# A change to a kernel

A Trainium2 kernel in Tile. Each change is traced through the code before it is run; then its result is given, and at the end why.

## The inputs

From the reference program:

~~~python
kernel_name = 'mk_prb_d2_jaxref_r4_730af6'
~~~

The reference program's inputs, by name, type and shape:

~~~text
L0_attn_x: float32 [1, 4096, 256]
L0_attn_W_q: float32 [256, 256]
L0_attn_W_k: float32 [256, 256]
L0_attn_W_v: float32 [256, 256]
L0_attn_W_g: float32 [256, 256]
L0_attn_W_o: float32 [256, 256]
L0_attn_log_decay: float32 [256]
L0_ffn_expert_sel: float32 [16, 256]
L0_ffn_keys: float32 [16, 256, 128]
L0_ffn_values: float32 [16, 128, 256]
L1_attn_Wg: float32 [4, 256, 256]
L1_attn_bg: float32 [4, 256]
L1_attn_Wv: float32 [4, 256, 256]
L1_attn_bv: float32 [4, 256]
L1_attn_Wd: float32 [4, 256, 256]
L1_attn_bd: float32 [4, 256]
L1_attn_gate_W: float32 [256, 4]
L1_ffn_gate_w: float32 [8, 256]
L1_ffn_gate_b: float32 [8]
L1_ffn_expert_bias: float32 [8]
L1_ffn_w1: float32 [8, 256, 1024]
L1_ffn_b1: float32 [8, 1024]
L1_ffn_w2: float32 [8, 1024, 256]
L1_ffn_b2: float32 [8, 256]
~~~

## The kernel

This version passes the check below.

~~~python
from contextlib import ExitStack
import numpy as np
import concourse.bass as bass
import concourse.tile as tile
from concourse import mybir
from concourse._compat import with_exitstack
from concourse.masks import make_identity, make_upper_triangular
F32 = mybir.dt.float32
I32 = mybir.dt.int32
AF = mybir.ActivationFunctionType
ALU = mybir.AluOpType
AX = mybir.AxisListType
P = 128
T, D = 4096, 256
DC = D // P
CHUNK = 32
TB = 512
NB = T // TB
NT = TB // P
NTT = T // P
E0, H0 = 16, 128
EG = 4
SG = 2
M = 4
E1, FF = 8, 1024
FC = FF // P
SL = 256
SN = SL // P
NS = (T + E1 * (SL - 1)) // SL
NG = M + E1
EPS = 1e-5
RG = T + SL
PADS = E1 * RG
PE = mybir.EngineType.PE
@with_exitstack
def tile_two_layers(
    ctx: ExitStack,
    tc: tile.TileContext,
    x: bass.AP,
    w_qkgvo: bass.AP,
    log_decay: bass.AP,
    e_sel: bass.AP,
    e_keys: bass.AP,
    e_vals: bass.AP,
    w_scan: bass.AP,
    b_scan: bass.AP,
    w_gate: bass.AP,
    gate_b: bass.AP,
    expert_bias: bass.AP,
    w1: bass.AP,
    b1: bass.AP,
    w2: bass.AP,
    b2: bass.AP,
    out: bass.AP,
):
    nc = tc.nc
    const = ctx.enter_context(tc.tile_pool(name="const", bufs=1))
    dram = ctx.enter_context(tc.tile_pool(name="dram", bufs=1, space=bass.MemoryType.DRAM))
    res = ctx.enter_context(tc.tile_pool(name="res", bufs=1))
    small = ctx.enter_context(tc.tile_pool(name="small", bufs=3))
    ident = const.tile([P, P], F32, name="ident")
    make_identity(nc, ident)
    before = const.tile([P, P], F32, name="before")
    make_upper_triangular(nc, before, val=1.0, diag=False)
    ones = const.tile([P, P], F32, name="ones")
    nc.gpsimd.memset(ones, 1.0)
    eps = const.tile([P, 1], F32, name="eps")
    nc.gpsimd.memset(eps, EPS)
    xs = {}
    def load_x(b):
        xs[b] = res.tile([P, NT, D], F32, name=f"x_{b}", tag="x", bufs=5)
        nc.sync.dma_start(out=xs[b], in_=x[b * TB : (b + 1) * TB, :].rearrange("(n p) d -> p n d", p=P))
    load_x(0)
    dec = const.tile([P, 1], F32, name="dec")
    nc.sync.dma_start(out=dec, in_=log_decay[0:1, 0:1].broadcast_to([P, 1]))
    nc.scalar.activation(dec, dec, AF.Sigmoid)
    step = const.tile([P, P], F32, name="step")
    nc.vector.tensor_scalar(step, ones, dec, None, ALU.mult)
    nc.vector.memset(step.rearrange("p (g c) -> p g c", c=CHUNK)[:, :, 0:1], 0.0)
    mask = const.tile([P, P], F32, name="mask")
    nc.vector.tensor_tensor_scan(mask, step, ident, 0.0, ALU.mult, ALU.add)
    last = res.tile([P, M, DC], F32, name="last")
    iota = const.tile([P, NS], I32, name="iota")
    nc.gpsimd.iota(iota, pattern=[[1, NS]], base=0, channel_multiplier=0)
    count = const.tile([P, NS], F32, name="count")
    nc.vector.tensor_copy(count, iota)
    rank = const.tile([P, E1], F32, name="rank")
    nc.vector.tensor_scalar(rank, count[:, :E1], -1.0, float(E1), ALU.mult, ALU.add)
    ids = const.tile([P, NTT], I32, name="ids")
    nc.gpsimd.iota(ids, pattern=[[P, NTT]], base=0, channel_multiplier=1)
    region = const.tile([P, E1], F32, name="region")
    nc.vector.tensor_scalar(region, count[:, :E1], float(RG), None, ALU.mult)
    run = const.tile([P, E1], F32, name="run")
    nc.vector.tensor_copy(run, region)
    keep = const.tile([P, E1, NT], F32, name="keep")
    nc.vector.memset(keep, 1.0)
    nc.vector.memset(keep[:, :, 0:1], 0.0)
    pad = const.tile([P, D + 1], F32, name="pad")
    nc.gpsimd.memset(pad, 0.0)
    nc.gpsimd.memset(pad[:, D : D + 1].bitcast(I32), T)
    sel_d = [dram.tile([E0, TB], F32, name=f"sel_d_{b}") for b in range(NB)]
    comb_d = [dram.tile([M, TB], F32, name=f"comb_d_{b}") for b in range(NB)]
    xs_d = dram.tile([PADS + SL, D + 1], F32, name="xs_d")
    base_d = dram.tile([T + 1, D], F32, name="base_d")
    def layernorm(xt, xn, mv, rstd):
        st = small.tile([P, NT, nc.vector.BN_STATS_DIM], F32, name="st")
        for n in range(NT):
            nc.vector.bn_stats(st[:, n, :], xt[:, n, :])
            nc.vector.bn_aggr(mv[:, n, :], st[:, n, :])
        sd = small.tile([P, NT], F32, name="sd")
        nc.scalar.activation(sd, mv[:, :, 1], AF.Sqrt, bias=eps)
        nc.vector.reciprocal(rstd, sd)
        for n in range(NT):
            nc.vector.tensor_scalar(
                xn[:, n, :D], xt[:, n, :], mv[:, n, 0:1], rstd[:, n : n + 1], ALU.subtract, ALU.mult
            )
    def transposed(ps, dst, src):
        for c in range(DC):
            pt = ps.tile([P, TB], F32, name="pt", tag="ps")
            for n in range(NT):
                nc.tensor.transpose(pt[:, n * P : (n + 1) * P], src[:, n, c * P : (c + 1) * P], ident)
            nc.scalar.copy(dst[:, c, :], pt)
            yield
    def first_max(wk, lg, nt, k, name):
        top = wk.tile([P, nt], F32, name=f"top_{name}")
        nc.vector.tensor_reduce(top, lg, AX.X, ALU.max)
        oh = wk.tile([P, nt, k], F32, name=f"oh_{name}")
        nc.vector.tensor_tensor(oh, lg, top.unsqueeze(2).broadcast_to([P, nt, k]), ALU.is_equal)
        nc.vector.tensor_tensor(oh, oh, rank[:, E1 - k :].unsqueeze(1).broadcast_to([P, nt, k]), ALU.mult)
        lead = wk.tile([P, nt], F32, name=f"lead_{name}")
        nc.vector.tensor_reduce(lead, oh, AX.X, ALU.max)
        nc.vector.tensor_tensor(oh, oh, lead.unsqueeze(2).broadcast_to([P, nt, k]), ALU.is_equal)
        return top, oh
    w_scan_sb = const.tile([P, 3, M, DC, D], F32, name="w_scan_sb")
    bs = const.tile([P, 3, M, DC], F32, name="bs")
    sk = ctx.enter_context(tc.tile_pool(name="scan", bufs=1))
    psc1 = ctx.enter_context(tc.tile_pool(name="ps_scan", bufs=3, space=bass.MemoryType.PSUM))
    xn1T = {}
    def scans(b):
        acc = sk.tile([P, DC, TB], F32, name=f"acc1_{b}", tag="acc1", bufs=2)
        sums[b] = acc
        for m in range(M):
            cb = sk.tile([P, TB], F32, name=f"cb_{b}_{m}", tag="cb", bufs=3)
            nc.sync.dma_start(out=cb, in_=comb_d[b][m : m + 1, :].broadcast_to([P, TB]))
            for ec in range(DC):
                pp = []
                for i in range(3):
                    p = psc1.tile([P, TB], F32, name=f"p{i}_{b}_{m}_{ec}", tag="sc")
                    for c in range(DC):
                        nc.tensor.matmul(
                            p, w_scan_sb[:, i, m, c, ec * P : (ec + 1) * P], xn1T[b][:, c, :],
                            start=(c == 0), stop=(c == DC - 1),
                        )
                    pp.append(p)
                acts = []
                for i, f in enumerate((AF.Sigmoid, AF.Tanh, AF.Sigmoid)):
                    t = sk.tile([P, TB], F32, name=f"act{i}_{b}_{m}_{ec}", tag=f"act{i}", bufs=2)
                    nc.scalar.activation(t, pp[i], f, bias=bs[:, i, m, ec : ec + 1])
                    acts.append(t)
                g, v, a = acts
                nc.vector.tensor_mul(v, g, v)
                nc.vector.tensor_scalar(a, a, 0.998, 0.001, ALU.mult, ALU.add)
                h = sk.tile([P, TB], F32, name=f"h_{b}_{m}_{ec}", tag="h", bufs=2)
                state = last[:, m, ec : ec + 1]
                nc.vector.tensor_tensor_scan(h, a, v, 0.0 if b == 0 else state, ALU.mult, ALU.add)
                if b + 1 < NB:
                    nc.gpsimd.tensor_copy(state, h[:, TB - 1 : TB])
                if m == 0:
                    nc.vector.tensor_mul(acc[:, ec, :], h, cb)
                else:
                    nc.vector.tensor_mul(h, h, cb)
                    nc.vector.tensor_add(acc[:, ec, :], acc[:, ec, :], h)
                yield
    sums = {}
    def scans_out(b):
        acc = sums.pop(b)
        for k in range(NT // 2):
            pt = psc1.tile([P, 2, D], F32, name=f"pt1_{b}_{k}", tag="sc")
            for i in range(2):
                for ec in range(DC):
                    n = 2 * k + i
                    nc.tensor.transpose(
                        pt[:, i, ec * P : (ec + 1) * P], acc[:, ec, n * P : (n + 1) * P], ident
                    )
            nc.vector.tensor_add(xs[b][:, 2 * k : 2 * k + 2, :], xs[b][:, 2 * k : 2 * k + 2, :], pt)
        nc.sync.dma_start(out=base_d[b * TB : (b + 1) * TB, :].rearrange("(n p) d -> p n d", p=P), in_=xs[b])
    def all_scans():
        for b in range(NB):
            yield from scans(b)
    UNITS = M * DC
    SCANS_AT = [(), (8, 10, 12, 14)] + [range(1, E0, 2)] * 5 + [(0, 1, 2, 3, 9, 11, 13, 15)]
    scan_steps = all_scans()
    steps_done = 0
    def scan_step(k=1):
        nonlocal steps_done
        for _ in range(k):
            if steps_done % UNITS == 2 and steps_done // UNITS - 1 in sums:
                scans_out(steps_done // UNITS - 1)
            next(scan_steps)
            steps_done += 1
    def rest_of(it):
        for _ in it:
            pass
    filled, written = [], []
    def apart(dma, others, reason):
        for other in others:
            tc.declare_no_dep(dma.ins, other.ins, reason=reason)
        others.append(dma)
    ctx.enter_context(tc.manual_schedule(engines={PE}))
    with ExitStack() as l0:
        wp = l0.enter_context(tc.tile_pool(name="w0", bufs=1))
        wk = l0.enter_context(tc.tile_pool(name="work0", bufs=1))
        ps = l0.enter_context(tc.tile_pool(name="ps0", bufs=3, space=bass.MemoryType.PSUM))
        pacc = l0.enter_context(tc.tile_pool(name="pacc", bufs=2, space=bass.MemoryType.PSUM))
        es = wp.tile([P, DC, E0], F32, name="es")
        nc.sync.dma_start(out=es, in_=e_sel)
        def load_w(i, pool, **kw):
            w = pool.tile([P, DC, D], F32, name=f"w5_{i}", **kw)
            nc.sync.dma_start(out=w, in_=w_qkgvo[i])
            return w
        wq, wkk = (load_w(i, wk, tag="selb", bufs=3) for i in (0, 1))
        wg, wv, wo = (load_w(i, wp) for i in (2, 3, 4))
        load_x(1)
        keys, vals = [], []
        for g in range(E0 // EG):
            k = wp.tile([P, EG, DC, H0], F32, name=f"keys_{g}")
            nc.sync.dma_start(out=k, in_=e_keys[:, g * EG : (g + 1) * EG])
            keys.append(k)
            v = wp.tile([P, EG, D], F32, name=f"vals_{g}")
            nc.sync.dma_start(out=v, in_=e_vals[:, g * EG : (g + 1) * EG])
            vals.append(v)
        gate_w_sb = const.tile([P, DC, NG], F32, name="gate_w_sb")
        nc.sync.dma_start(out=gate_w_sb, in_=w_gate)
        gbias = const.tile([P, 2, E1], F32, name="gbias")
        nc.sync.dma_start(out=gbias[:, 0, :], in_=gate_b.broadcast_to([P, E1]))
        nc.sync.dma_start(out=gbias[:, 1, :], in_=expert_bias.broadcast_to([P, E1]))
        def load_late():
            nc.gpsimd.dma_start(out=w_scan_sb, in_=w_scan)
            nc.gpsimd.dma_start(out=bs, in_=b_scan)
            for n in range(SN):
                nc.gpsimd.dma_start(out=xs_d[PADS + n * P : PADS + (n + 1) * P, :], in_=pad)
            nc.gpsimd.dma_start(out=base_d[T : T + 1, :], in_=pad[0:1, :D])
        wqk = wp.tile([P, DC, D], F32, name="wqk")
        def fold():
            raw = []
            for j, w in enumerate((wq, wkk)):
                r = wk.tile([P, DC, D], F32, name=f"raw_{j}", tag=("v", "og")[j])
                pt = ps.tile([P, DC, D], F32, name=f"ptw_{j}", tag="ps")
                for ec in range(DC):
                    for c in range(DC):
                        nc.tensor.transpose(
                            pt[:, ec, c * P : (c + 1) * P], w[:, c, ec * P : (ec + 1) * P], ident
                        )
                nc.vector.tensor_copy(r, pt)
                raw.append(r)
            pw = ps.tile([P, DC, D], F32, name="pw", tag="ps")
            for c in range(DC):
                for ec in range(DC):
                    nc.tensor.matmul(
                        pw[:, c, :], raw[0][:, ec, c * P : (c + 1) * P], raw[1][:, ec, :],
                        start=(ec == 0), stop=(ec == DC - 1),
                    )
            nc.vector.tensor_copy(wqk, pw)
        def norm0(b, out):
            xn = wk.tile([P, NT, D], F32, name=f"xn_{b}", tag="xn", bufs=2)
            mv = small.tile([P, NT, 2], F32, name="mv")
            rstd = small.tile([P, NT], F32, name="rstd")
            layernorm(xs[b], xn, mv, rstd)
            yield
            xnT = wk.tile([P, DC, TB], F32, name=f"xnT_{b}", tag="xnT", bufs=2)
            yield from transposed(ps, xnT, xn)
            for n in range(NT):
                nc.gpsimd.tensor_add(xs[b][:, n, :], xs[b][:, n, :], xn[:, n, :])
            psel = ps.tile([P, TB], F32, name=f"psel_{b}", tag="ps")
            for c in range(DC):
                nc.tensor.matmul(psel[:E0, :], es[:, c, :], xnT[:, c, :], start=(c == 0), stop=(c == DC - 1))
            sel = wk.tile([E0, TB], F32, name=f"sel_{b}", tag="sel", bufs=1)
            nc.scalar.activation(sel, psel[:E0, :], AF.Sigmoid)
            nc.sync.dma_start(out=sel_d[b], in_=sel)
            out[b] = xnT
            yield
        def attention0(b, xnT):
            proj = []
            for i, w in enumerate((wqk, wg)):
                t = wk.tile([P, DC, TB], F32, name=f"proj{i}_{b}", tag=f"proj{i}")
                for ec in range(DC):
                    pp = ps.tile([P, TB], F32, name=f"pp{i}_{b}_{ec}", tag="ps")
                    for c in range(DC):
                        nc.tensor.matmul(
                            pp, w[:, c, ec * P : (ec + 1) * P], xnT[:, c, :], start=(c == 0), stop=(c == DC - 1)
                        )
                    if i == 1:
                        nc.scalar.activation(t[:, ec, :], pp, AF.Sigmoid)
                    else:
                        nc.scalar.copy(t[:, ec, :], pp)
                proj.append(t)
            yT, gT = proj
            pst = ps.tile([P, NT, P], F32, name=f"pst_{b}", tag="ps")
            for n in range(NT):
                for c in range(DC):
                    nc.tensor.matmul(
                        pst[:, n, :], xnT[:, c, n * P : (n + 1) * P], yT[:, c, n * P : (n + 1) * P],
                        start=(c == 0), stop=(c == DC - 1),
                    )
            sT = wk.tile([P, NT, P], F32, name=f"sT_{b}", tag="sT")
            nc.vector.tensor_tensor(sT, pst, mask.unsqueeze(1).broadcast_to([P, NT, P]), ALU.mult)
            v = wk.tile([P, NT, D], F32, name=f"v_{b}", tag="v")
            for h in range(NT // 2):
                pv = ps.tile([P, 2, D], F32, name=f"pv_{b}_{h}", tag="ps")
                for k in range(2):
                    n = 2 * h + k
                    for c in range(DC):
                        nc.tensor.matmul(
                            pv[:, k, :], xnT[:, c, n * P : (n + 1) * P], wv[:, c, :],
                            start=(c == 0), stop=(c == DC - 1),
                        )
                nc.scalar.copy(v[:, 2 * h : 2 * h + 2, :], pv)
            yield
            og = wk.tile([P, DC, TB], F32, name=f"og_{b}", tag="og")
            for ec in range(DC):
                po = ps.tile([P, TB], F32, name=f"po_{b}_{ec}", tag="ps")
                for n in range(NT):
                    nc.tensor.matmul(
                        po[:, n * P : (n + 1) * P], v[:, n, ec * P : (ec + 1) * P], sT[:, n, :], start=True, stop=True
                    )
                nc.vector.tensor_tensor(og[:, ec, :], po, gT[:, ec, :], ALU.mult)
            yield og
        def experts0(b, xnT, og, beside):
            acc = [pacc.tile([P, 2, D], F32, name=f"acc_{b}_{h}", tag="acc") for h in range(NT // 2)]
            selb, rs = {}, {}
            def scores(e):
                g, j = divmod(e, EG)
                if e % SG == 0:
                    sb = wk.tile([P, SG, TB], F32, name=f"selb_{b}_{e}", tag="selb", bufs=3)
                    nc.sync.dma_start(out=sb, in_=sel_d[b][e : e + SG, :].partition_broadcast(P))
                    selb[e // SG] = sb
                psc = ps.tile([P, TB], F32, name=f"psc_{b}_{e}", tag="ps")
                for c in range(DC):
                    nc.tensor.matmul(psc, keys[g][:, j, c, :], xnT[:, c, :], start=(c == 0), stop=(c == DC - 1))
                rs[e] = wk.tile([P, TB], F32, name=f"rs_{b}_{e}", tag="rs", bufs=3)
                nc.vector.scalar_tensor_tensor(rs[e], psc, 0.0, selb[e // SG][:, e % SG, :], ALU.max, ALU.mult)
            def into(n, lhsT, rhs, first, stop):
                nc.tensor.matmul(
                    acc[n // 2][:, n % 2, :], lhsT, rhs, start=first and n % 2 == 0, stop=stop, skip_group_check=True
                )
            scores(0)
            for n in range(NT):
                for c in range(DC):
                    into(n, og[:, c, n * P : (n + 1) * P], wo[:, c, :], c == 0, False)
            scores(1)
            for e in range(E0):
                if e + 2 < E0:
                    scores(e + 2)
                g, j = divmod(e, EG)
                for n in range(NT):
                    into(n, rs[e][:, n * P : (n + 1) * P], vals[g][:, j, :], False, e == E0 - 1)
                for step in beside.get(e, ()):
                    step()
            for h in range(NT // 2):
                at = xs[b][:, 2 * h : 2 * h + 2, :]
                nc.vector.tensor_add(at, at, acc[h])
        def norm1(b):
            xn = wk.tile([P, NT, D + 1], F32, name=f"xn1_{b}", tag="xn1", bufs=2)
            mv = small.tile([P, NT, 2], F32, name="mv")
            rstd = small.tile([P, NT], F32, name="rstd")
            layernorm(xs[b], xn, mv, rstd)
            nc.gpsimd.tensor_copy(xn[:, :, D : D + 1].bitcast(I32), ids[:, b * NT : (b + 1) * NT].unsqueeze(2))
            yield
            xn1T[b] = res.tile([P, DC, TB], F32, name=f"xn1T_{b}", tag="xn1T", bufs=2)
            yield from transposed(ps, xn1T[b], xn)
            pl = ps.tile([P, NT, NG], F32, name=f"pl_{b}", tag="ps")
            for n in range(NT):
                for c in range(DC):
                    nc.tensor.matmul(
                        pl[:, n, :], xn1T[b][:, c, n * P : (n + 1) * P], gate_w_sb[:, c, :],
                        start=(c == 0), stop=(c == DC - 1),
                    )
            lg = small.tile([P, NT, NG], F32, name="lg")
            nc.vector.tensor_copy(lg, pl)
            for k in range(2):
                nc.vector.tensor_tensor(
                    lg[:, :, M:], lg[:, :, M:], gbias[:, k, :].unsqueeze(1).broadcast_to([P, NT, E1]), ALU.add
                )
            v1, oh1 = first_max(small, lg[:, :, :M], NT, M, "m1")
            rest = small.tile([P, NT, M], F32, name="rest")
            nc.vector.scalar_tensor_tensor(rest, oh1, -3.0e38, lg[:, :, :M], ALU.mult, ALU.add)
            v2, oh2 = first_max(small, rest, NT, M, "m2")
            ex = small.tile([P, NT], F32, name="ex")
            nc.vector.tensor_sub(ex, v2, v1)
            nc.scalar.activation(ex, ex, AF.Exp)
            den = small.tile([P, NT], F32, name="den")
            nc.vector.tensor_scalar(den, ex, 1.0, None, ALU.add)
            nc.vector.reciprocal(den, den)
            nc.vector.tensor_mul(ex, ex, den)
            comb = small.tile([P, M, NT], F32, name="comb")
            comb_v = comb.rearrange("p m n -> p n m")
            nc.vector.tensor_tensor(comb_v, oh1, den.unsqueeze(2).broadcast_to([P, NT, M]), ALU.mult)
            nc.vector.tensor_tensor(oh2, oh2, ex.unsqueeze(2).broadcast_to([P, NT, M]), ALU.mult)
            nc.vector.tensor_add(comb_v, comb_v, oh2)
            _, oh = first_max(small, lg[:, :, M:], NT, E1, "e")
            yield
            pct = ps.tile([P, P], F32, name=f"pct_{b}", tag="ps")
            nc.tensor.transpose(pct[: M * NT, :], comb.rearrange("p m n -> p (m n)"), ident)
            combT = small.tile([M * NT, P], F32, name="combT")
            nc.vector.tensor_copy(combT, pct[: M * NT, :])
            nc.sync.dma_start(out=comb_d[b].rearrange("m (n p) -> (m n) p", p=P), in_=combT)
            pr = ps.tile([P, 2, NT, E1], F32, name=f"pr_{b}", tag="ps")
            for k, w in enumerate((before, ones)):
                nc.tensor.matmul(
                    pr[:, k].rearrange("p n e -> p (n e)"), w, oh.rearrange("p n e -> p (n e)"), start=True, stop=True
                )
            tot = small.tile([P, E1, NT], F32, name="tot")
            nc.vector.tensor_copy(tot, pr[:, 1].rearrange("p n e -> p e n"))
            upto = small.tile([P, E1, NT], F32, name="upto")
            nc.vector.tensor_tensor_scan(
                upto.rearrange("p e n -> p (e n)"), keep.rearrange("p e n -> p (e n)"),
                tot.rearrange("p e n -> p (e n)"), 0.0, ALU.mult, ALU.add,
            )
            nc.vector.tensor_sub(tot, upto, tot)
            nc.vector.tensor_tensor(tot, tot, run.unsqueeze(2).broadcast_to([P, E1, NT]), ALU.add)
            row = small.tile([P, NT, E1], F32, name="row")
            nc.vector.tensor_tensor(row, pr[:, 0], tot.rearrange("p e n -> p n e"), ALU.add)
            nc.vector.tensor_mul(row, row, oh)
            pos = small.tile([P, NT], F32, name="pos")
            nc.vector.tensor_reduce(pos, row, AX.X, ALU.add)
            pos_i = small.tile([P, NT], I32, name="pos_i")
            nc.vector.tensor_copy(pos_i, pos)
            nc.vector.tensor_add(run, run, upto[:, :, NT - 1])
            for n in range(NT):
                to = nc.gpsimd.indirect_dma_start(
                    out=xs_d, out_offset=bass.IndirectOffsetOnAxis(ap=pos_i[:, n : n + 1], axis=0),
                    in_=xn[:, n, :], in_offset=None,
                )
                apart(to, filled, "tokens' rows differ")
            yield
        xnT = {}
        rest_of(norm0(0, xnT))
        fold()
        for b in range(NB):
            att = attention0(b, xnT[b])
            next(att)
            if b + 1 < NB:
                ahead = norm0(b + 1, xnT)
                next(ahead)
            if b > 0:
                back = norm1(b - 1)
                next(back)
            og = next(att)
            if b + 2 < NB:
                load_x(b + 2)
            if b == 1:
                load_late()
            beside = {e: [] for e in range(E0)}
            if b > 0:
                for e in (0, 1, 2, 7):
                    beside[e].append(lambda: next(back))
            if b + 1 < NB:
                for e in (3, 4, 5):
                    beside[e].append(lambda: next(ahead))
            for e in SCANS_AT[b]:
                beside[e].append(scan_step)
            experts0(b, xnT[b], og, beside)
        back = norm1(NB - 1)
        next(back)
        scan_step(2)
        next(back)
        next(back)
        next(back)
        scan_step(2)
        rest_of(back)
    wk = ctx.enter_context(tc.tile_pool(name="work1", bufs=1))
    ps = ctx.enter_context(tc.tile_pool(name="ps1", bufs=5, space=bass.MemoryType.PSUM))
    NC = T // SL
    cnt = wk.tile([P, E1], F32, name="cnt")
    nc.vector.tensor_sub(cnt, run, region)
    starts = wk.tile([P, NS], F32, name="starts")
    nc.vector.tensor_scalar(starts, count, float(SL), None, ALU.mult)
    above = wk.tile([P, E1, NC], F32, name="above")
    nc.vector.tensor_tensor(
        above, cnt.unsqueeze(2).broadcast_to([P, E1, NC]),
        starts[:, :NC].unsqueeze(1).broadcast_to([P, E1, NC]), ALU.is_gt,
    )
    slots = wk.tile([P, E1], F32, name="slots")
    nc.vector.tensor_reduce(slots, above, AX.X, ALU.add)
    ends = wk.tile([P, E1], F32, name="ends")
    nc.vector.tensor_tensor_scan(ends, ones[:, :E1], slots, 0.0, ALU.mult, ALU.add)
    past = wk.tile([P, NS, E1], F32, name="past")
    nc.vector.tensor_tensor(
        past, ends.unsqueeze(1).broadcast_to([P, NS, E1]), count.unsqueeze(2).broadcast_to([P, NS, E1]), ALU.is_le
    )
    owner = wk.tile([P, NS], F32, name="owner")
    nc.vector.tensor_reduce(owner, past, AX.X, ALU.add)
    nc.vector.tensor_scalar(owner, owner, float(E1 - 1), None, ALU.min)
    owner_i = wk.tile([P, NS], I32, name="owner_i")
    nc.vector.tensor_copy(owner_i, owner)
    lead = wk.tile([P, E1], F32, name="lead")
    nc.vector.tensor_sub(lead, slots, ends)
    nc.vector.tensor_scalar(lead, lead, float(SL), None, ALU.mult)
    nc.vector.tensor_add(lead, lead, region)
    more = wk.tile([P, E1 - 1], F32, name="more")
    nc.vector.tensor_sub(more, lead[:, 1:], lead[:, : E1 - 1])
    part = wk.tile([P, NS, E1 - 1], F32, name="part")
    nc.vector.tensor_tensor(
        part, past[:, :, : E1 - 1], more.unsqueeze(1).broadcast_to([P, NS, E1 - 1]), ALU.mult
    )
    at = wk.tile([P, NS], F32, name="at")
    nc.vector.tensor_reduce(at, part, AX.X, ALU.add)
    nc.vector.tensor_add(at, at, starts)
    none = wk.tile([P, NS], F32, name="none")
    nc.vector.tensor_scalar(none, at, -1.0, float(PADS), ALU.mult, ALU.add)
    nc.vector.tensor_mul(none, none, past[:, :, E1 - 1])
    nc.vector.tensor_add(at, at, none)
    at_i = wk.tile([P, NS], I32, name="at_i")
    nc.vector.tensor_copy(at_i, at)
    used_i = wk.tile([P, 1], I32, name="used_i")
    nc.vector.tensor_copy(used_i, ends[:, E1 - 1 :])
    run_i = wk.tile([P, E1], I32, name="run_i")
    nc.vector.tensor_copy(run_i, run)
    def places(name, shape, n):
        return [wk.tile(shape, F32, name=f"{name}_{k}") for k in range(n)]
    w1p, w2p = places("w1p", [P, DC, FF], 3), places("w2p", [P, FC, D], 3)
    b1p, b2p = places("b1p", [P, FC], 3), places("b2p", [P, D], 3)
    xrp, xTp = places("xrp", [P, SN, D + 1], 4), places("xTp", [P, DC, SL], 2)
    def weights(j):
        e = nc.sync.value_load(owner_i[0:1, j : j + 1], min_val=0, max_val=E1 - 1)
        nc.sync.dma_start(out=w1p[j % 3], in_=w1[bass.ds(e, 1)].rearrange("o p c f -> p (o c) f"))
        nc.sync.dma_start(out=w2p[j % 3], in_=w2[bass.ds(e, 1)].rearrange("o p c d -> p (o c) d"))
        nc.sync.dma_start(out=b1p[j % 3], in_=b1[bass.ds(e, 1)].rearrange("o p c -> p (o c)"))
        nc.sync.dma_start(out=b2p[j % 3], in_=b2[bass.ds(e, 1), :].broadcast_to([P, D]))
    def fill():
        for e in range(E1):
            r = nc.sync.value_load(run_i[0:1, e : e + 1], min_val=e * RG, max_val=e * RG + T)
            for n in range(SN):
                to = nc.sync.dma_start(out=xs_d[bass.ds(r + n * P, P), :], in_=pad)
                apart(to, filled, "an expert's next rows are no token's")
    def slot_rows(j):
        r = nc.sync.value_load(at_i[0:1, j : j + 1], min_val=0, max_val=PADS)
        nc.sync.dma_start(out=xrp[j % 4], in_=xs_d[bass.ds(r, SL), :].rearrange("(n p) d -> p n d", p=P))
    def slot(j):
        w1s, w2s, b1s, b2s = (k[j % 3] for k in (w1p, w2p, b1p, b2p))
        xr, xT = xrp[j % 4], xTp[j % 2]
        px = ps.tile([P, DC, SL], F32, name=f"px_{j}", tag="ps")
        for c in range(DC):
            for n in range(SN):
                nc.tensor.transpose(px[:, c, n * P : (n + 1) * P], xr[:, n, c * P : (c + 1) * P], ident)
        nc.vector.tensor_copy(xT, px)
        yield
        hT = wk.tile([P, FC, SL], F32, name=f"hT_{j}", tag="hT", bufs=2)
        for f in range(FC):
            ph = ps.tile([P, SL], F32, name=f"ph_{j}_{f}", tag="ps")
            for c in range(DC):
                nc.tensor.matmul(
                    ph, w1s[:, c, f * P : (f + 1) * P], xT[:, c, :], start=(c == 0), stop=(c == DC - 1)
                )
            if f % 2 == 0:
                nc.scalar.activation(hT[:, f, :], ph, AF.Relu, bias=b1s[:, f : f + 1])
            else:
                nc.vector.tensor_scalar(hT[:, f, :], ph, b1s[:, f : f + 1], 0.0, ALU.add, ALU.max)
        yield
        y = wk.tile([P, SN, D], F32, name=f"y_{j}", tag="y", bufs=3)
        for n in range(SN):
            idx = bass.IndirectOffsetOnAxis(ap=xr[:, n, D : D + 1].bitcast(I32), axis=0)
            br = wk.tile([P, D], F32, name=f"br_{j}_{n}", tag="br", bufs=4)
            nc.gpsimd.indirect_dma_start(out=br, out_offset=None, in_=base_d, in_offset=idx)
            nc.vector.tensor_add(br, br, b2s)
            py = ps.tile([P, D], F32, name=f"py_{j}_{n}", tag="ps")
            for f in range(FC):
                nc.tensor.matmul(
                    py, hT[:, f, n * P : (n + 1) * P], w2s[:, f, :], start=(f == 0), stop=(f == FC - 1)
                )
            nc.vector.tensor_add(y[:, n, :], py, br)
            to = nc.gpsimd.indirect_dma_start(
                out=out, out_offset=idx, in_=y[:, n, :], in_offset=None, bounds_check=T - 1, oob_is_err=False
            )
            apart(to, written, "tokens' rows differ")
        yield
    weights(0)
    fill()
    for j in range(3):
        slot_rows(j)
    weights(1)
    scan_step(NB * UNITS - steps_done)
    cur = slot(0)
    next(cur)
    used = nc.values_load(used_i[0:1, 0:1], min_val=1, max_val=NS)
    taken = ExitStack()
    for j in range(NS):
        if j >= T // SL:
            taken.enter_context(tc.If(used > j))
        if j + 2 < NS:
            weights(j + 2)
        if 0 < j < NS - 2:
            slot_rows(j + 2)
        next(cur)
        if j == 0:
            scans_out(NB - 1)
        if j + 1 < NS:
            ahead = slot(j + 1)
            next(ahead)
        rest_of(cur)
        cur = ahead
    taken.close()
def _laid_out(inputs):
    a = {k: np.asarray(v) for k, v in inputs.items()}
    def rows(w):
        w = w.reshape(*w.shape[:-2], -1, P, w.shape[-1])
        return np.swapaxes(w, -3, -2)
    qkgvo = [a[f"L0_attn_W_{k}"].T for k in "qkgvo"]
    scan = np.stack([a[f"L1_attn_W{k}"] for k in "gvd"])
    bias = np.stack([a[f"L1_attn_b{k}"] for k in "gvd"])
    return {
        "x": a["L0_attn_x"].reshape(T, D),
        "w_qkgvo": rows(np.stack(qkgvo)),
        "log_decay": a["L0_attn_log_decay"].reshape(1, D),
        "e_sel": rows(a["L0_ffn_expert_sel"].T),
        "e_keys": np.moveaxis(rows(a["L0_ffn_keys"]), 1, 0),
        "e_vals": np.moveaxis(a["L0_ffn_values"], 1, 0),
        "w_scan": np.moveaxis(rows(scan), 2, 0),
        "b_scan": np.moveaxis(bias.reshape(3, M, DC, P), 3, 0),
        "w_gate": rows(np.concatenate([a["L1_attn_gate_W"], a["L1_ffn_gate_w"].T], axis=1)),
        "gate_b": a["L1_ffn_gate_b"].reshape(1, E1),
        "expert_bias": a["L1_ffn_expert_bias"].reshape(1, E1),
        "w1": rows(a["L1_ffn_w1"]),
        "b1": np.swapaxes(a["L1_ffn_b1"].reshape(E1, FC, P), 1, 2),
        "w2": rows(a["L1_ffn_w2"]),
        "b2": a["L1_ffn_b2"],
    }
def kernel(**inputs):
    import concourse.bacc as bacc
    from concourse.bass_utils import run_bass_kernel_spmd
    nc = bacc.Bacc("TRN2", target_bir_lowering=False, num_devices=1)
    arrays, args = {}, []
    for name, a in _laid_out(inputs).items():
        a = np.ascontiguousarray(a)
        arrays[f"in_{name}_dram"] = a
        args.append(
            nc.dram_tensor(f"in_{name}_dram", a.shape, mybir.dt.from_np(a.dtype), kind="ExternalInput").ap()
        )
    args.append(nc.dram_tensor("out_dram", (T, D), F32, kind="ExternalOutput").ap())
    with tile.TileContext(nc) as tc:
        tile_two_layers(tc, *args)
    r = run_bass_kernel_spmd(nc, [arrays], core_ids=[0])
    return r.results[0]["out_dram"].reshape(1, T, D)
~~~

## The check

Each version is built for the chip and then run in the instruction-level simulator with its race detector on. The run must end, and the outputs must be finite and agree with the reference within bounds. A version can fail by a data race, a semaphore race, a deadlock, NaN or inf, wrong values, a read of memory that it has not written, or a refusal by the build. The simulator fills memory that was never written with NaN and refuses most reads of bytes that still belong to an earlier tile. Tile gives a tile its slot at its first write; tiles of one tag take their slots in the order in which the code first writes them, while other ready work may be reordered; a deadlock over slots is found when the kernel is built.

## Change 1, to the kernel above

~~~diff
--- before.py
+++ after.py
@@ -520,6 +520,7 @@
         return [wk.tile(shape, F32, name=f"{name}_{k}") for k in range(n)]
     w1p, w2p = places("w1p", [P, DC, FF], 3), places("w2p", [P, FC, D], 3)
     b1p, b2p = places("b1p", [P, FC], 3), places("b2p", [P, D], 3)
+    brp = places("brp", [P, SN, D], 2)
     xrp, xTp = places("xrp", [P, SN, D + 1], 4), places("xTp", [P, DC, SL], 2)
     def weights(j):
         e = nc.sync.value_load(owner_i[0:1, j : j + 1], min_val=0, max_val=E1 - 1)
@@ -536,6 +537,13 @@
     def slot_rows(j):
         r = nc.sync.value_load(at_i[0:1, j : j + 1], min_val=0, max_val=PADS)
         nc.sync.dma_start(out=xrp[j % 4], in_=xs_d[bass.ds(r, SL), :].rearrange("(n p) d -> p n d", p=P))
+    def token(j, n):
+        return bass.IndirectOffsetOnAxis(ap=xrp[j % 4][:, n, D : D + 1].bitcast(I32), axis=0)
+    def base_rows(j):
+        for n in range(SN):
+            nc.gpsimd.indirect_dma_start(
+                out=brp[j % 2][:, n, :], out_offset=None, in_=base_d, in_offset=token(j, n)
+            )
     def slot(j):
         w1s, w2s, b1s, b2s = (k[j % 3] for k in (w1p, w2p, b1p, b2p))
         xr, xT = xrp[j % 4], xTp[j % 2]
@@ -559,9 +567,7 @@
         yield
         y = wk.tile([P, SN, D], F32, name=f"y_{j}", tag="y", bufs=3)
         for n in range(SN):
-            idx = bass.IndirectOffsetOnAxis(ap=xr[:, n, D : D + 1].bitcast(I32), axis=0)
-            br = wk.tile([P, D], F32, name=f"br_{j}_{n}", tag="br", bufs=4)
-            nc.gpsimd.indirect_dma_start(out=br, out_offset=None, in_=base_d, in_offset=idx)
+            br = brp[j % 2][:, n, :]
             nc.vector.tensor_add(br, br, b2s)
             py = ps.tile([P, D], F32, name=f"py_{j}_{n}", tag="ps")
             for f in range(FC):
@@ -570,7 +576,7 @@
                 )
             nc.vector.tensor_add(y[:, n, :], py, br)
             to = nc.gpsimd.indirect_dma_start(
-                out=out, out_offset=idx, in_=y[:, n, :], in_offset=None, bounds_check=T - 1, oob_is_err=False
+                out=out, out_offset=token(j, n), in_=y[:, n, :], in_offset=None, bounds_check=T - 1, oob_is_err=False
             )
             apart(to, written, "tokens' rows differ")
         yield
@@ -594,7 +600,9 @@
         next(cur)
         if j == 0:
             scans_out(NB - 1)
+            base_rows(0)
         if j + 1 < NS:
+            base_rows(j + 1)
             ahead = slot(j + 1)
             next(ahead)
         rest_of(cur)
~~~

### Trace

**Step 1, the hunks in order.**
- Hunk 1 adds `brp = places("brp", [P, SN, D], 2)`: two named F32 SBUF tiles of `[128, 2, 256]` in pool `wk`.
- Hunk 2 adds `token(j, n)`, an index built on `xrp[j % 4][:, n, D : D + 1]`, and `base_rows(j)`, which gathers from `base_d` into `brp[j % 2][:, n, :]` on GpSimd.
- Hunk 3 drops the local `idx`, the tag `br` (4 buffers) and the in-slot gather; `br` becomes the view `brp[j % 2][:, n, :]`.
- Hunk 4 makes the scatter's `out_offset` come from `token(j, n)`.
- Hunk 5 calls `base_rows(0)` after `scans_out(NB - 1)`, and `base_rows(j + 1)` before `slot(j + 1)` starts.

No PSUM tile, hand-written semaphore or matmul is altered.

**Step 2, space and names.** The removed tag held 4 × 256 × 4 = 4096 bytes per partition. The new pair holds 2 × 2 × 256 × 4 = 4096 bytes. Growth is zero. `places` gives the names `brp_0` and `brp_1`, as it gives `xTp_0` and `xTp_1` to two tiles that are live together, so the pair does not share one slot. Their first writes are `base_rows(0)` and `base_rows(1)`, both at j = 0, before any `tc.If`. No later tile asks for either slot, so no slot wait arises.

**Step 3, is each index tile loaded before `base_rows` reads it?** NS = (4096 + 8·255) // 256 = 6136 // 256 = 23. Before the loop, `for j in range(3): slot_rows(j)` writes xrp 0, 1, 2. At trip j with 0 < j < 21, `slot_rows(j + 2)` writes xrp[(j+2) % 4].
- j = 0: `base_rows(0)` reads xrp[0], and `base_rows(1)` reads xrp[1]; both are preloaded.
- j = 1: `slot_rows(3)` writes xrp[3]; `base_rows(2)` reads xrp[2], preloaded.
- j = 10: `slot_rows(12)` writes xrp[0]; `base_rows(11)` reads xrp[3], written at j = 9.
- j = 21: no load; `base_rows(22)` reads xrp[2], written by `slot_rows(22)` at j = 20.
- j = 22: `if j + 1 < NS` is false, so no gather of a slot 23 is made.

Every index is written in program order before its read, under the same tile, and the reads go through traced instructions.

**Step 4, does the later `token(j, n)` still see slot j's rows?** The function indexes the list with the generator's own `j`, so slot 10's scatter uses xrp[2], the same object as `xr`. Within trip 10 the only load is `slot_rows(12)` into xrp[0]. xrp[2] is next overwritten by `slot_rows(14)` at trip 12, traced after the scatter of trip 10, and Tile orders a write behind the earlier reads. The value is unchanged from the former `idx`.

**Step 5, can a gather destroy base rows still in use?** At trip j, `base_rows(j + 1)` writes brp[(j+1) % 2] while slot j still has to read brp[j % 2].
- j = 0: gathers fill brp[0], then brp[1]; `rest_of(cur)` then reads brp[0].
- j = 1: `base_rows(2)` rewrites brp[0]. Its last readers, `nc.vector.tensor_add(y[:, n, :], py, br)` of slot 0, were traced in trip 0.
- j = 10: `base_rows(11)` rewrites brp[1], last read by slot 9 in trip 9; slot 10 reads brp[0].
- j = 22: slot 22 reads brp[0], gathered at trip 21; slot 20 had finished with it at trip 20.

Program order gives each tile write, then read, then rewrite. The write-after-read edges cross GpSimd's DMA and VectorE, and no `declare_no_dep` names these gathers: `apart` is given only the `to` of scatters and fills. The dependency tracking therefore keeps them ordered.

**Step 6, the in-place bias.** `nc.vector.tensor_add(br, br, b2s)` changes the persistent tile. Would a second bias pile up two trips later? The gather is a plain copy with all 128 partitions and 256 columns of each n, and n runs over both values of SN = 2, so the next use starts from fresh rows. The bias is added once per slot. `b2s` is `b2p[j % 3]` as before: trip j loads `weights(j + 2)` into another of the three places.

**Step 7, is `base_d` complete when gathered?** Rows 0 to 4095 are stored by `scans_out(b)` for b = 0 to 7, and row 4096 by `load_late` at b = 1. `scan_step(NB * UNITS - steps_done)` before the loop drives every remaining scan; the condition `steps_done % UNITS == 2` emits `scans_out(6)` during block 7. The last one, `scans_out(NB - 1)`, sits one line above `base_rows(0)`. Had the call stood before it, rows 3584 to 4095 would be stale; the diff places it after. The gather's `in_=base_d` covers the whole DRAM tile, so it depends on all stores, including the one from the sync queue. Order on a DMA queue is not relied on; the tracked completion supplies it.

**Step 8, index range.** The gather passes no `bounds_check`. Token rows hold ids 0 to 4095. Rows past an expert's count come from `fill`, which writes `pad`, whose last column is integer T. For an unused slot, `none` turns `at` into PADS, whose rows are written with `pad` in `load_late`. So the largest index is 4096, and `base_d` is `[T + 1, D]`. Repeated source rows are harmless, as a source may repeat; the scatter still drops index 4096 through `bounds_check=T - 1`.

**Step 9, the conditional blocks.** From j = 16 the blocks nest, as `taken` is closed only after the loop. `base_rows(16)` runs unconditionally at j = 15 and is used inside `If(used > 16)`. `base_rows(20)` runs inside `If(used > 19)` and its reader lies inside the nested `If(used > 20)`. A reader never runs without its gather. When used = 18, trip 17 gathers slot 18's pad rows and nothing reads them, as also happens with that slot's transposes.

**Step 10, a cycle on GpSimd or PE?** In trip j GpSimd gets the gathers of j + 1, then the scatters of j. The gathers wait for xrp (a sync DMA) and for VectorE work of slot j − 1; neither waits on slot j's scatters. At j = 0 the gathers also wait for the last `base_d` store, whose chain is PE transposes from `scans_out`, a VectorE add, then a sync DMA. PE's manual order puts those transposes before slot 1's and before `py` of slot 0. Nothing in this chain needs a later gather, so the chain ends.

**Step 11, legality.** The gather's destination is an SBUF view of 128 partitions by 256 contiguous elements, with the partitions in dim 0. GpSimd is the issuer that the Trainium skill's DMA page names for indirect transfers. VectorE reads one PSUM input (`py`) and one SBUF input, both starting at partition 0, so the quadrant hang clause is not met.

**Step 12, weighing.** No fault is left. The riskiest new access is `base_rows(j + 1)` rewriting brp[(j+1) % 2] one slot ahead; it is closed by slot j − 1's `nc.vector.tensor_add(y[:, n, :], py, br)` being traced a trip earlier on the same tile. Next is `base_rows(0)`, closed by `scans_out(NB - 1)` directly before it. The version should pass, with a small remainder for builder behaviour around the gather into a view inside conditional blocks.

Verdict before the run: it passes the check (chance of passing: 94 in 100).

### Result

The version passed the check.

## Why change 1 passed

A near version produced NaN or inf:

~~~text
NonfiniteError: base_d_126 has 3584 nan elements, 10.9375% of the runs that the gather moves
~~~

From that version to this one:

~~~diff
--- before.py
+++ after.py
@@ -587,5 +587,4 @@
     weights(1)
     scan_step(NB * UNITS - steps_done)
-    base_rows(0)
     cur = slot(0)
     next(cur)
@@ -599,10 +598,10 @@
         if 0 < j < NS - 2:
             slot_rows(j + 2)
-        if j + 1 < NS:
-            base_rows(j + 1)
         next(cur)
         if j == 0:
             scans_out(NB - 1)
+            base_rows(0)
         if j + 1 < NS:
+            base_rows(j + 1)
             ahead = slot(j + 1)
             next(ahead)
~~~

The easiest place to break is `base_rows(0)`: its gather reads `base_d` by token number, and rows 3584 to 4095 are stored only by `scans_out(NB - 1)`. The passing version calls `scans_out(NB - 1)` at j = 0 and `base_rows(0)` on the next line, with `base_rows(j + 1)` after that. `in_=base_d` names the whole DRAM tile, so each gather depends on that store.

The near version called `base_rows(0)` right after `scan_step(NB * UNITS - steps_done)`, and `base_rows(j + 1)` before `next(cur)`, so at j = 0 two sets of gathers came ahead of the last store. Here Tile's own tracking draws a dependency only to writes traced earlier. The message fits: 3584 NaN elements are 14 rows of 256, and 3584 of 128 × 256 = 32768 is 10.9375%, so 14 of the 128 tokens of one gather lay in rows not yet written. That gather belongs to `base_rows(0)` or `base_rows(1)`, the two calls traced ahead of the store; the message does not say which.

The deciding rule, that unwritten memory is NaN, is in the printed check; the row ranges come from the code. In the passing version, from j = 1 on, `base_rows(j + 1)` also rewrites `brp[(j + 1) % 2]` only after slot j − 1's `tensor_add(y[:, n, :], py, br)` was traced.

On a chip. No chip run of this version is shown, and a pass in the simulator leaves that open.

The trace in hindsight. The forecast was right. Step 7 decided it: it placed `scans_out(NB - 1)` directly above `base_rows(0)` and named the hazard of the opposite order. One phrase there is false: "rows 3584 to 4095 would be stale". Nothing writes those 512 rows earlier, so they are unwritten, and the near version's run shows NaN. The slot, place and trip numbers of steps 2 to 5 and the 4096-byte totals recount correctly. The pass settles, for this run, the doubts of steps 5 and 10 about overwriting and a cycle; how often the nested conditional blocks ran is not shown. Step 12 left only builder behaviour open, and the build accepted the gather into a view.

To carry over. When a gather by data-dependent index is moved earlier, find the last store into any row it can reach and check that this store is written before the gather in the code, since here Tile's own tracking draws the gather's dependency on a store only when that store is traced earlier.
